# A change to a kernel

A Trainium2 kernel in Tile. Each change is traced through the code before it is run; then its result is given, and at the end why.

## The kernel

This version passes the check below. Parts that the changes do not touch are left out, as marked.

~~~python
import math
from contextlib import ExitStack
import concourse.bass as bass
import concourse.tile as tile
from concourse import mybir
from concourse.masks import make_identity
from concourse._compat import with_exitstack
F32 = mybir.dt.float32
BF16 = mybir.dt.bfloat16
I32 = mybir.dt.int32
AF = mybir.ActivationFunctionType
ALU = mybir.AluOpType
AX = mybir.AxisListType
PSUM = bass.MemoryType.PSUM
DRAM = bass.MemoryType.DRAM
P = 128
B, T, D = 2, 2048, 256
NT = B * T
NTILE = NT // P
ND = D // P
E, FF, K2, CAP = 8, 1024, 2, 640
NF = FF // P
NSLOT = E * CAP
LN_EPS = 1e-5
EXP_MIN = -87.33654
SKIP = 65536.0
NULL = K2 * NSLOT
PB = CAP // P
RW = D + 2
# ... lines 30 to 36 stand in the diff
W_B2 = W_2 + NF * D
WW = W_B2 + D
DI, DS, DTR, DC = 512, 16, 64, 4
NC = DI // P
TC = 512
NJ = TC // P
NCHUNK = NT // TC
RMS_EPS = 1.1920929e-07
PR = 2
NP = NC // PR
GROUPS = (4, 4, 8, 8, 8)
GT = max(GROUPS)
class Need:
    def __init__(self, pe=0.0, act=0.0, dve=0.0, pool=0.0, bank=0, free=0, after=None, sets=None,
                 late=0.0):
        us = {"pe": pe, "act": act, "dve": dve, "pool": pool}
        self.us = {e: t for e, t in us.items() if t}
        self.bank, self.free, self.sets, self.late = int(bank), free, sets, late
        self.after = None if after is None or after[1] < 0 else after
class Side:
# ... lines 57 to 60 left out
    def __init__(self):
        self.busy = dict.fromkeys(self.OWN, 0.0)
        self.banks = [0.0, 0.0]
        self.marks, self.chains = {}, []
    def begin(self, chain, at=0.0, rank=None):
        chain = [chain, None, at]
        self.chains.insert(len(self.chains) if rank is None else rank, chain)
        self.advance(chain)
    def mark(self, mark, at=None):
        self.marks[mark] = max(self.busy.values()) if at is None else at
    def did(self, **us):
        for e, t in us.items():
            self.busy[e] += t
    def advance(self, chain):
        need = next(chain[0], None)
        while need is not None and not isinstance(need, Need):
            self.begin(need, chain[2], 0)
            need = next(chain[0], None)
        chain[1] = need
        if need is None:
            self.chains.remove(chain)
    def start(self, chain):
        need, ready = chain[1], chain[2]
        if need.bank:
            ready = max(ready, min(self.banks))
        if need.after:
            ready = max(ready, self.marks[need.after])
        return ready, max([ready] + [self.busy[e] for e in need.us])
    def step(self, chain):
        need = chain[1]
        at = self.start(chain)[1]
        for e, us in need.us.items():
            self.busy[e] = at + us
        end = chain[2] = at + max(need.us.values(), default=0.0)
        if need.bank:
            self.banks.remove(min(self.banks))
        self.banks += [end] * need.free
        if need.sets:
            self.mark(need.sets, end + need.late)
        else:
            chain[2] += need.late
        self.advance(chain)
    def may(self, chain):
        need = chain[1]
        return need.bank <= len(self.banks) and (need.after is None or need.after in self.marks)
    def fits(self, chain, now):
        ready = self.start(chain)[0]
        return all(
            self.busy[e] <= now + self.BEHIND[e] and ready <= self.busy[e] + self.EARLY[e]
            for e in chain[1].us
        )
    def slot(self):
        for e, us in self.OWN.items():
            self.busy[e] = max(self.busy[e], self.busy["dve"] - self.OWN["dve"]) + us
        now = max(self.busy[e] - ahead for e, ahead in self.AHEAD.items())
        for e in self.busy:
            self.busy[e] = max(self.busy[e], now)
        go = True
        while go:
            go = False
            for chain in list(self.chains):
                if self.may(chain) and self.fits(chain, now):
                    self.step(chain)
                    go = True
    def until(self, mark):
        while mark[1] >= 0 and mark not in self.marks:
            self.step(min(filter(self.may, self.chains), key=lambda c: self.start(c)[1]))
def yield_from(steps):
    while True:
        try:
            next(steps)
        except StopIteration as end:
            return end.value
class Feed:
    def __init__(self, kernel, todo, data, pool, pre="", nids=8, nrows=4):
        self.nc, self.pool, self.pre = kernel.nc, pool, pre
        self.expert = kernel.ins["expert_in"], kernel.ins["expert_out"]
        self.idx, _, self.widx = todo
        self.lists, self.rows, _ = data
        self.nids, self.nrows = nids, nrows
        self.ids, self.xb = {}, {}
    def gather(self, out, src, idx, last):
        self.nc.gpsimd.indirect_dma_start(
            out=out, out_offset=None, in_=src,
            in_offset=bass.IndirectOffsetOnAxis(ap=idx, axis=0),
            bounds_check=last, oob_is_err=False,
        )
    def ids_of(self, u):
        if u not in self.ids:
            t = self.ids[u] = self.pool.tile(
                [P, UB], I32, tag=self.pre + "ids", name="ids", bufs=self.nids
            )
            for j in range(UB):
                self.gather(t[:, j : j + 1], self.lists[:, :], self.idx[:, u, j : j + 1], NULL)
    def rows_of(self, u):
        if u not in self.xb:
            t = self.xb[u] = self.pool.tile(
                [P, UB, RW], F32, tag=self.pre + "xb", name="xb", bufs=self.nrows
            )
            for j in range(UB):
                self.gather(
                    t[:, j, :], self.rows[:, :], self.ids[u][:, j : j + 1], self.rows.shape[0] - 1
                )
    def params_of(self, u, to):
        n = to.shape[1]
        parts = [to] if n < WW else [to[:, :W_2], to[:, W_2:]]
        for a in parts:
            src = self.expert[a.shape[1] != W_2]
            self.gather(a, src, self.widx[:, u : u + 1], E * P - 1)
class Kernel:
# ... lines 171 to 173 left out
    def setup(self):
# ... lines 175 to 177 left out
        self.keep = self.ctx.enter_context(self.tc.tile_pool(name="keep", bufs=1))
        self.wa = self.keep.tile([P, W_2], F32, tag="wa", name="wa")
        self.wb = self.keep.tile([P, WW - W_2], F32, tag="wb", name="wb")
        dp = self.ctx.enter_context(self.tc.tile_pool(name="scratch", bufs=1, space=DRAM))
# ... lines 182 to 187 left out
        self.before = const([P, P], "before")
# ... lines 189 to 206 left out
        self.marks = const([P, K2 * CAP // UN + 1], "marks")
        nc.gpsimd.iota(self.marks, pattern=[[UN, K2 * CAP // UN + 1]], base=0, channel_multiplier=0,
                       allow_small_or_imprecise_dtypes=True)
# ... lines 210 to 253 left out
        self.chan = const([P, NC, DC + 3], "chan")
# ... lines 255 to 274 left out
        self.rows = [
            dp.tile([n + 1, RW], F32, tag=f"rows{i}", name="rows") for i, n in enumerate(sizes)
        ]
        self.lists = [dp.tile([NULL + 1, 1], I32, tag=f"list{i}", name="lists") for i in range(3)]
        with self.tc.tile_pool(name="once", bufs=1) as once:
# ... lines 280 to 287 left out
        self.acc = dp.tile([NT, D], F32, tag="acc", name="acc")
    def tiles(self, rows, n=NJ):
# ... lines 290 to 293 left out
    def route(self, x, t0, pool, bank, rows, pair=None):
# ... lines 295 to 301 left out
        def psum(name, shape):
            ps, tag = bank(name)
            return ps.tile(shape, F32, tag=tag, name=name)
# ... lines 305 to 308 left out
        yield Need(dve=0.4)
# ... lines 310 to 312 left out
        yield Need(pool=1.6)
# ... lines 314 to 318 left out
        for j in range(n):
            yield Need(act=0.45)
            nc.scalar.activation(
                row[:, j, :D], x[:, j, :], AF.Identity,
                bias=nmr[:, j : j + 1], scale=rstd[:, j : j + 1],
# ... lines 324 to 335 left out
        for j0 in range(0, n, 4):
            xT = pool.tile([P, NC, 4 * P], F32, tag="r_xT", name="xT")[:, :ND, :]
            for k in range(ND):
                yield Need(pe=0.5, bank=1)
                tp = psum("tp", [P, 4, P])
# ... lines 341 to 376 left out
        yield Need(dve=0.4, act=0.2)
# ... lines 378 to 381 left out
        key = t("key")
# ... lines 383 to 404 left out
        yield Need(pe=0.4, bank=1)
# ... lines 406 to 423 left out
        yield Need(dve=2.0, free=1)
        tot = pp[:, 1, :].rearrange("p (q j) -> p q j", j=n)
        step, sums = t("step", [P, Q * n], bufs=1), t("sums", [P, Q * n], bufs=1)
# ... lines 427 to 449 left out
        at, late = t("at", W3), t("late", W3)
# ... lines 451 to 456 left out
    def enlist(self, t, bank, lo, at, t0):
        nc, n = self.nc, lo.shape[1]
        yield Need(dve=1.6)
# ... lines 460 to 467 left out
        yield Need(dve=0.6)
        nc.vector.tensor_tensor(eqb, tall(self.block, WN), wide(at, WN), ALU.is_equal)
        yield Need(pool=0.8)
# ... lines 471 to 474 left out
        yield Need(pool=0.8)
        nc.gpsimd.tensor_scalar(num[:, :, :, 1, :], eqb, self.part[:, 0:1], 1.0, ALU.mult, ALU.mult)
        yield Need(pe=0.8, bank=1)
        ps, tag = bank("ll")
# ... lines 479 to 485 left out
        yield Need(dve=0.5, free=1)
# ... lines 487 to 497 left out
    def store_list(self, pool, bank, to, none=NT):
        nc, n = self.nc, K2 * E * PB
        yield Need(pe=0.4, bank=1)
        ps, tag = bank("lists")
        lp = ps.tile([P, P], F32, tag=tag, name="lists")[:n, :]
        nc.tensor.transpose(lp, self.list.rearrange("p c b -> p (c b)"), self.ident)
        yield Need(dve=0.3, free=1)
# ... lines 505 to 517 left out
    def plan(self, t, M, kept, half, nu, off, size=MU):
        v = self.nc.vector
        V = nu.shape[1]
        WV, WE, WB = [P, M, V], [P, M, E], [P, M, UB]
# ... lines 522 to 529 left out
        yield Need(dve=0.8)
# ... lines 531 to 538 left out
        yield Need(dve=1.0)
# ... lines 540 to 549 left out
        yield Need(dve=1.0)
# ... lines 551 to 563 left out
        r, m, at, s = t("r", WB), [t(f"m{i}", WB) for i in range(4)], t("at", WB), t("s", WB)
# ... lines 565 to 570 left out
        yield Need(dve=1.0)
# ... lines 572 to 575 left out
        yield Need(dve=1.0)
        m0 = t("first", WB)
# ... lines 578 to 582 left out
    def fetches(self, t, name, eu, nwb, known=0):
        v, n = self.nc.vector, eu.shape[1]
        same, at, widx = t("same", [P, n]), t("at2", [P, n]), t(name, [P, n], I32)
# ... lines 586 to 592 left out
    def index(self, t, name, at, keep=None):
# ... lines 594 to 611 left out
    def scatter_add(self, dst, ids, y, last):
        self.nc.gpsimd.indirect_dma_start(
            out=dst, out_offset=bass.IndirectOffsetOnAxis(ap=ids, axis=0), in_=y, in_offset=None,
            bounds_check=last, oob_is_err=False, compute_op=ALU.add,
        )
    def units(self, lo, hi, todo, w, data, feed, pool, ps, then={}):
        nc = self.nc
        m0, acc = todo[1], data[2]
        ids, xb, xT, gate = feed.ids, feed.xb, {}, {}
        def transpose(u):
            if u >= hi:
                return
            tp = ps.tile([P, ND, UN], F32, tag="tp", name="tp", bufs=2)
# ... lines 625 to 629 left out
            xT[u] = pool.tile([P, ND, UN], F32, tag="xbT", name="xbT", bufs=2)
            nc.vector.tensor_copy(xT[u], tp)
            gate[u] = pool.tile([P, UB], F32, tag="gate", name="gate", bufs=3)
# ... lines 633 to 637 left out
        def hidden(u):
            w1, b1, _, _ = self.parts(w[u % NWB])
            h = pool.tile([P, NF, UN], F32, tag="h", name="h", bufs=2)
            for f in range(0, NF, 2):
                hp = ps.tile([P, 2, UN], F32, tag="hp", name="hp", bufs=3)
                self.into_hidden(hp, f, w1, xT[u])
                for q in range(2):
                    nc.scalar.activation(
                        h[:, f + q, :], hp[:, q, :], AF.Relu, bias=b1[:, f + q : f + q + 1]
                    )
            return h
        def finish(u, h):
            _, _, w2, b2 = self.parts(w[u % NWB])
            y = pool.tile([P, UB, D], F32, tag="y", name="y", bufs=3)
            for j in range(UB):
                yp = ps.tile([P, D], F32, tag="yp", name="yp", bufs=3)
                self.from_hidden(yp, j, w2, h)
                nc.vector.tensor_tensor(y[:, j, :], yp, b2, ALU.add)
                nc.vector.tensor_scalar_mul(y[:, j, :], y[:, j, :], gate[u][:, j : j + 1])
                self.scatter_add(acc[:, :], ids[u][:, j : j + 1], y[:, j, :], NT - 1)
        def fetch(u):
            if u < hi:
                feed.rows_of(u)
                feed.params_of(u, w[u % NWB])
        def fetch_ids(u):
            if u < hi:
                feed.ids_of(u)
# ... lines 665 to 675 left out
            transpose(u + 1)
            finish(u, h)
            fetch(u + NWB)
    def into_hidden(self, hp, f, w1, xT):
        for q in range(2):
            for k in range(ND):
                self.nc.tensor.matmul(
                    hp[:, q, :], lhsT=w1[:, k, (f + q) * P : (f + q + 1) * P],
                    rhs=xT[:, k, :], start=(k == 0), stop=(k == ND - 1),
                )
    def from_hidden(self, yp, j, w2, h):
        for f in range(NF):
            self.nc.tensor.matmul(
                yp, lhsT=h[:, f, j * P : (j + 1) * P], rhs=w2[:, f, :],
                start=(f == 0), stop=(f == NF - 1),
            )
    def bank(self):
        if not self.lone:
            return self.mm, "mm"
        self.spare = self.spare[1:] + self.spare[:1]
        return self.spare[-1]
    def spread_units(self, feed, m0, acc, last, pool, name, slots, known):
        nc = self.nc
        n = len(slots)
        wa, wb = self.wa, self.wb
        w1, b1, w2, b2 = self.parts(wa, wb)
        if not known:
            yield Need(pool=2.1, sets=(name + "ids", 0), late=3.0)
            feed.ids_of(0)
            yield Need(pool=1.0, sets=(name + "wa", 0), late=9.0)
            feed.params_of(0, wa)
            yield Need(pool=2.2, sets=(name + "rows", 0), late=3.5, after=(name + "ids", 0))
# ... lines 708 to 720 stand in the diff
                for j in range(UB):
                    nc.tensor.transpose(
# ... lines 723 to 776 stand in the diff
        return t
    def run_units(self, name, n, todo, more, w, data, feed, pool, then={}):
        tc = self.tc
        more = self.nc.values_load(more[0:1, 0:1], min_val=0, max_val=MU)
        with tc.tile_pool(name=f"{name}_eps", bufs=2, space=PSUM) as ps, tc.manual_schedule():
            self.units(0, n, todo, w, data, feed, pool, ps, then)
        with tc.If(more > 0):
            with tc.tile_pool(name=f"{name}_xps", bufs=2, space=PSUM) as ps:
                self.units(n, MU, todo, w, data, Feed(self, todo, data, feed.pool), pool, ps)
    def moe1(self):
        tc, nc = self.tc, self.nc
        v = nc.vector
        with ExitStack() as ctx:
            pool = ctx.enter_context(tc.tile_pool(name="m1", bufs=1))
            self.start_lists()
            with tc.tile_pool(name="m1_route", bufs=2) as rp, tc.tile_pool(
                name="m1_ps", bufs=2, space=PSUM
            ) as ps:
                x = [rp.tile([P, n, D], F32, tag=f"x{i}", name="x", bufs=1) for i, n in enumerate(GROUPS)]
                t0 = 0
                for i, n in enumerate(GROUPS):
# ... lines 798 to 804 left out
                for i, n in enumerate(GROUPS):
                    for _ in self.route(x[i], t0, rp, lambda tag: (ps, self.BANK[tag]), [self.rows[0]]):
                        pass
                    for j in range(0, n, 4):
                        nc.sync.dma_start(
                            out=self.tiles(self.acc, 4)[(t0 + j) // 4], in_=x[i][:, j : j + 4, :]
# ... lines 811 to 816 left out
            with tc.tile_pool(name="m1_lps", bufs=1, space=PSUM) as ps:
                for _ in self.store_list(pool, lambda tag: (ps, tag), self.lists[0]):
                    pass
            t, keep = self.scratch(pool), self.scratch(self.keep)
# ... lines 821 to 828 left out
            at, m0, eu, cu, _ = yield_from(self.plan(t, MU, kept, half, nu, off))
            over, o2, ok = t("over", [P, 1]), t("o2", [P, 1]), t("ok", [P, 1])
            v.tensor_scalar_add(over, cu[:, E - 1 : E], -float(NU_A))
            v.tensor_scalar_add(o2, cu[:, K2 * E - 1 :], -float(NU_A + NU_B))
            v.tensor_tensor(over, over, o2, ALU.max)
            v.tensor_scalar_max(over, over, 0.0)
            v.tensor_scalar(ok, over, 0.0, None, ALU.is_equal)
            more = t("more_i", [P, 1], I32)
            v.tensor_copy(more, over)
            todo = self.index(t, "idx", at), m0, self.fetches(t, "widx", eu, NWB, 1)
            rest = slice(NU_A, NU_A + NU_B)
            m0b = keep("m0b", [P, NU_B, UB])
            v.tensor_copy(m0b, m0[:, rest, :])
            self.rest = (
                self.index(keep, "idxb", at[:, rest, :], ok), m0b,
# ... lines 844 to 850 stand in the diff
                self.feed_b.params_of(0, self.wb)
            then = {NU_A - 4: begin_rest, NU_A - 2: lambda: self.feed_b.rows_of(0)}
            self.run_units("m1", NU_A, todo, more, w, data, Feed(self, todo, data, pool), pool, then)
    def room(self, tiles):
        free = [[a, 0] for a in tiles]
        def t(name, shape, dtype=F32):
            n = math.prod(shape[1:])
            a = next(a for a in free if a[1] + n <= a[0].shape[1])
            view = a[0][:, a[1] : a[1] + n]
            a[1] += n
            if len(shape) == 2:
                return view
            axes = " ".join(f"a{i}" for i in range(1, len(shape)))
# ... lines 864 to 866 left out
    def plan_half(self, pool):
        v = self.nc.vector
        keep = self.scratch(self.keep)
        t = self.room([pool.tile([P, NF * UN], F32, tag="e_h", name="room")])
        half = self.kept("half")
        yield from self.store_list(pool, lambda tag: (self.mm, "mm"), self.lists[1], NT // 2)
        tot, off = t("tot", [P, E]), t("off", [P, E])
        v.tensor_tensor(tot, half[:, :E], half[:, E:], ALU.add)
        nu = self.need(t, tot, "nu", ALU.is_ge, 1)
        v.tensor_scalar_mul(off, nu, 0.0)
        yield Need(dve=0.6)
        at, m0, eu, _, cx = yield from self.plan(t, NU_C, half, half, nu, off)
        yield Need(dve=1.0)
        done, d2 = keep("done", [P, E]), t("d2", [P, E])
        v.tensor_scalar(d2, cx, -1.0, float(NU_C), ALU.mult, ALU.add)
        v.tensor_scalar_max(d2, d2, 0.0)
        v.tensor_tensor(done, d2, nu, ALU.min)
        m0c = keep("m0c", [P, NU_C, UB])
        v.tensor_copy(m0c, m0)
        self.done = half, done
        self.todo = self.index(keep, "idxc", at), m0c, self.fetches(keep, "widxc", eu, 1)
        yield Need(dve=0.2, sets=("planned", 0))
    def plan_rest(self, pools):
        v, work = self.nc.vector, pools["work"]
        keep = self.scratch(self.keep)
        t = self.room([
            work.tile([P, n], F32, tag=tag, name="room")
            for tag, n in (("x", NJ * D), ("rT", ND * TC), ("xd", TC), ("th", TC))
        ])
        yield from self.store_list(pools["exp"], lambda tag: (self.mm, "mm"), self.lists[2])
        yield Need(dve=1.0)
# ... lines 898 to 903 left out
        at, m0, eu, cu, _ = yield from self.plan(t, MU, kept, half, nu, done, MU // 3)
# ... lines 905 to 911 left out
        todo = self.index(keep, "idxd", at), m0d, self.fetches(lasting, "widxd", eu, NWB, 1)
        data = self.lists[2], self.rows[1], self.out
        self.last = todo, data, Feed(self, todo, data, self.io)
        feed = self.last[2]
        yield Need(pool=4.2, late=3.0)
        feed.ids_of(0)
        feed.ids_of(1)
        yield Need(pool=3.2)
        feed.rows_of(0)
        feed.params_of(0, self.w0)
        yield Need(pool=4.2)
        feed.rows_of(1)
        feed.ids_of(2)
        yield Need(sets=("planned", 1))
    def moe2(self):
        todo, data, feed = self.last
        with self.tc.tile_pool(name="m2", bufs=1) as pool:
            w = self.other_experts(pool, self.w0)
            self.run_units("m2", NU_D, todo, self.more, w, data, feed, pool)
    def chunk_front(self, i, pools, ch, before):
        nc = self.nc
        pool, stp, ps, dr = pools["work"], pools["state"], pools["ps"], pools["dram"]
        W1 = [P, TC]
        v, g, act = nc.vector, nc.gpsimd, nc.scalar
        yield Need(late=2.5, after=("b", NU_B - 1 if i == NCHUNK // 2 else -1))
        x = pool.tile([P, NJ, D], F32, tag="x", name="x")
        nc.sync.dma_start(out=x, in_=self.tiles(self.acc)[i])
        def small(name, bufs=1):
# ... lines 940 to 945 left out
        yield Need(dve=0.4)
# ... lines 947 to 951 left out
        yield Need(pool=1.3)
        g.tensor_scalar(ms, mv[:, :, 1], LN_EPS, 1.0, ALU.add, ALU.mult)
        self.pow_half(rstd, ms)
        yield Need(pool=1.7)
# ... lines 956 to 959 left out
        yield Need(pool=1.0)
# ... lines 961 to 970 left out
        yield Need(after=("z", NC * i - 1))
        rT = yield from self.transpose_tokens(pool, ps, x, "rT")
        edge = ch["edge"] = stp.tile([P, NC, DC - 1], F32, tag="edge", name="edge")
        xc, xpad, cv, held = {}, {}, {}, {}
        ch["xc"], ch["zs"], ch["dt"], ch["dtu"] = xc, {}, {}, {}
        def pad(c):
            t = xpad[c] = pool.tile([P, TC + DC - 1], F32, tag="xpad", name="xpad", bufs=2)
            if before is None:
                g.memset(t[:, : DC - 1], 0.0)
            else:
                g.tensor_copy(t[:, : DC - 1], before["edge"][:, c, :])
            act.copy(t[:, DC - 1 :], held.pop(c))
            g.tensor_copy(edge[:, c, :], t[:, TC:])
        def conv(c, k0):
            if k0 == 0:
                cv[c] = ps.tile(W1, F32, tag="mm", name="cv_ps")
            for k in range(k0, k0 + 2):
                nc.tensor.matmul(
                    cv[c], lhsT=self.taps[:, c, k, :], rhs=xpad[c][:, k : k + TC],
                    start=(k == 0), stop=(k == DC - 1),
                )
        def silu(c):
            th = held[c, "th"] = pool.tile(W1, F32, tag="th", name="th")
            act.activation(cv[c], cv[c], AF.Identity, bias=self.half[:, c, DC : DC + 1])
            yield Need(act=0.6)
            act.activation(th, cv[c], AF.Tanh)
        def gated(c):
            xc[c] = pool.tile(W1, F32, tag="xc", name="xc", bufs=8)
            v.scalar_tensor_tensor(xc[c], held.pop((c, "th")), 1.0, cv.pop(c), ALU.add, ALU.mult)
        yield self.gates(i, pools, ch, rT)
        yield Need(pe=1.75, bank=1)
        held[0] = self.project(pools, rT, 0)
        for c in range(NC):
            yield Need(act=0.6, pool=0.4, free=1)
            pad(c)
            if c:
                yield Need(dve=0.68, free=1, after=("scan", NP * i + (c - 1) // PR - 4))
                gated(c - 1)
            yield Need(pe=1.75, bank=1)
            conv(c, 0)
            if c + 1 < NC:
                yield Need(pe=1.75, bank=1)
                held[c + 1] = self.project(pools, rT, c + 1)
            yield Need(pe=1.75)
            conv(c, 2)
            yield Need(act=0.6)
            yield from silu(c)
        yield Need(dve=0.68, free=1, after=("scan", NP * i + (NC - 1) // PR - 4))
        gated(NC - 1)
        NR = DTR + 2 * DS
        for c in range(NC):
            yield Need(pe=0.9, bank=c == 0)
            if c == 0:
                xp = ps.tile(W1, F32, tag="mm", name="x_ps")[:NR, :]
            nc.tensor.matmul(
                xp, lhsT=self.w_x[:, c, :], rhs=xc[c], start=(c == 0), stop=(c == NC - 1)
            )
        xd = pool.tile(W1, F32, tag="xd", name="xd")[:NR, :]
        yield Need(act=0.6, free=1, sets=("bc", i))
        act.copy(xd, xp)
        bc = ch["bc"] = dr.tile([2 * DS, TC], F32, tag="bc", name="bc")
        nc.sync.dma_start(out=bc[:, :], in_=xd[DTR:NR, :])
        yield self.log1p(i, pool, ch)
        for c in range(NC):
            yield Need(pe=0.9, bank=1)
            dp, bias = ps.tile(W1, F32, tag="mm", name="dt_ps"), self.chan[:, c, DC : DC + 1]
            nc.tensor.matmul(
                dp, lhsT=self.w_dt[:, c * P : (c + 1) * P], rhs=xd[:DTR, :], start=True, stop=True
            )
            yield Need(act=0.68, after=("scan", NP * i + c // PR - 2))
            if c % PR == 0:
                ch["dtu"][c // PR] = pool.tile([P, PR, TC], F32, tag="dtu", name="dtu", bufs=2)
            act.activation(ch["dtu"][c // PR][:, c % PR, :], dp, AF.Relu, bias=bias)
            yield Need(act=0.66)
            act.activation(dp, dp, AF.Abs, bias=bias)
            yield Need(act=0.6, free=1, sets=("ey", NC * i + c))
            ey = ch["dt"][c] = pool.tile(W1, F32, tag="dt", name="dt", bufs=4)
            act.activation(ey, dp, AF.Exp, scale=-1.0)
    def log1p(self, i, pool, ch):
        act, g, W1 = self.nc.scalar, self.nc.gpsimd, [P, TC]
        for c in range(NC):
            yield Need(act=0.63, after=("ey", NC * i + c))
            ey, rl = ch["dt"][c], ch["dtu"][c // PR][:, c % PR, :]
            if c == 0:
                act.preload_act_table_set("natural_log_exp_and_others")
            w1 = pool.tile(W1, F32, tag="w1", name="w1")
            act.activation(w1, ey, AF.Identity, bias=1.0)
            yield Need(pool=1.27)
            g.tensor_tensor(rl, rl, ey, ALU.add)
            yield Need(act=0.7)
            act.activation(w1, w1, AF.Identity, bias=self.minus)
            yield Need(act=0.63)
            act.activation(ey, ey, AF.Ln, bias=1.0)
            yield Need(pool=1.27)
            g.tensor_tensor(rl, rl, w1, ALU.subtract)
            yield Need(pool=1.27)
            g.tensor_tensor(ey, ey, rl, ALU.add)
            yield Need(pool=1.27, sets=("dt", NC * i + c))
            g.tensor_tensor(rl, ey, ch["xc"][c], ALU.mult)
    def gates(self, i, pools, ch, rT):
        nc, pool = self.nc, pools["work"]
        for c in range(NC):
            yield Need(pe=1.75, bank=1, after=("scan", NP * i + c // PR - 2))
            zp = self.project(pools, rT, NC + c)
            yield Need(act=0.6)
            th = pool.tile([P, TC], F32, tag="tz", name="tz")
            nc.scalar.activation(th, zp, AF.Tanh, scale=0.5)
            yield Need(dve=0.68, free=1, sets=("z", NC * i + c))
            zc = ch["zs"][c] = pool.tile([P, TC], F32, tag="zs", name="zs", bufs=4)
            nc.vector.scalar_tensor_tensor(zc, th, 1.0, zp, ALU.add, ALU.mult)
    def project(self, pools, rT, m):
        mp = pools["ps"].tile([P, TC], F32, tag="mm", name="in_ps")
        for k in range(ND):
            self.nc.tensor.matmul(
                mp, lhsT=self.w_in[:, k, m * P : (m + 1) * P], rhs=rT[:, k, :],
                start=(k == 0), stop=(k == ND - 1),
            )
        return mp
    def transpose_tokens(self, pool, ps, x, name):
        nc = self.nc
        xT = pool.tile([P, ND, TC], F32, tag=name, name=name)
        for k in range(ND):
            yield Need(pe=0.5, bank=1)
            tp = ps.tile([P, NJ, P], F32, tag="mm", name="tp")
# ... lines 1095 to 1099 left out
    def recurrence(self, pools, chunks, side):
        nc = self.nc
        sp, bcp, stp = pools["scan"], pools["bc"], pools["state"]
        W1 = [P, TC]
        order = [
            (i, p * PR + q, s) for i in range(NCHUNK) for p in range(NP) for s in range(DS)
            for q in range(PR)
        ]
        pairs = order[::PR]
        dA, db, bt, ct, y, h, hc = {}, {}, {}, {}, {}, {}, {}
        def load(n):
            if n < len(pairs):
                i, _, s = pairs[n]
                side.until(("bc", i))
                bt[n] = bcp.tile(W1, F32, tag="bt", name="bt")
                ct[n] = bcp.tile(W1, F32, tag="ct", name="ct", bufs=4)
# ... lines 1116 to 1118 left out
        def drive(k):
            if k < len(order):
                i, c, s = order[k]
                n, q = divmod(k, PR)
                if q == 0:
                    if s == 0:
                        side.until(("dt", NC * i + c + PR - 1))
# ... lines 1126 to 1128 left out
                db[k] = sp.tile(W1, F32, tag="db", name="db", bufs=4)
                nc.gpsimd.tensor_tensor(db[k], chunks[i]["dtu"][c // PR][:, q, :], bt[n], ALU.mult)
        def decay(k):
            if k < len(order):
                i, c, s = order[k]
                dA[k] = pools["dA"].tile(W1, F32, tag="dA", name="dA")
                nc.scalar.activation(
                    dA[k], chunks[i]["dt"][c], AF.Exp, scale=self.A[:, c, s : s + 1]
                )
        def scan(k):
            i, c, s = order[k]
            ch = chunks[i]
            if k % (NC * DS) == 0:
                ch["state"] = stp.tile([P, NC, DS], F32, tag="st", name="st")
            h[k] = pools["h"].tile(W1, F32, tag="h", name="h")
            nc.vector.tensor_tensor_scan(
                h[k], dA.pop(k), db.pop(k),
                chunks[i - 1]["state"][:, c, s : s + 1] if i % (T // TC) else 0.0,
                ALU.mult, ALU.add,
            )
# ... lines 1149 to 1155 stand in the diff
            if s == 0:
                y[c] = pools["yps"].tile(W1, F32, tag="y", name="y_ps")
            nc.tensor.matmul(y[c], lhsT=self.ident, rhs=hc.pop(k), start=(s == 0), stop=(s == DS - 1))
            side.did(pe=0.88)
        def gate(k):
            i, c, _ = order[k]
            ch = chunks[i]
            side.until(("out", i - 1))
            yc = ch["yc"][c] = pools["work"].tile(W1, F32, tag="yc", name="yc", bufs=4)
            nc.vector.scalar_tensor_tensor(
                yc, ch["xc"][c], self.chan[:, c, DC + 1 : DC + 2], y[c], ALU.mult, ALU.add
            )
            side.until(("z", NC * i + c))
            nc.gpsimd.tensor_tensor(yc, yc, ch["zs"][c], ALU.mult)
            side.did(dve=0.75, pool=1.27)
            if k % PR == PR - 1:
                side.mark(("scan", NP * i + c // PR))
        for k in range(3):
            drive(k)
        self.lone = False
        for k in range(2):
            decay(k)
        for k in range(len(order) + 1):
            if k < len(order):
                scan(k)
                decay(k + 2)
            if k:
                output(k - 1)
# ... lines 1184 to 1189 stand in the diff
    def chunk_tail(self, i, pools, ch):
        nc = self.nc
        pool, ps = pools["work"], pools["ps"]
        g, W1 = nc.gpsimd, [P, TC]
        y = ch["yc"]
        yield Need(late=2.5)
        x = pool.tile([P, NJ, D], F32, tag="xt", name="xt")
        nc.sync.dma_start(out=x, in_=self.tiles(self.acc)[i])
        yield Need(after=("scan", NP * i + NP - 1))
        def pairs(lhs, w, name, out, add):
            for j in range(0, NJ, 2):
                for q in range(2):
                    yield Need(pe=1.75, bank=q == 0)
                    if q == 0:
                        op = ps.tile([P, 2, D], F32, tag="mm", name=name)
                    for c in range(NC):
                        nc.tensor.matmul(
                            op[:, q, :], lhsT=lhs(c)[:, (j + q) * P : (j + q + 1) * P],
                            rhs=w[:, c, :], start=(c == 0), stop=(c == NC - 1),
                        )
                yield Need(dve=0.68, free=1)
                nc.vector.tensor_tensor(out[:, j : j + 2, :], add[:, j : j + 2, :], op, ALU.add)
        u = v = pool.tile([P, NJ, RW], F32, tag="r_row", name="v")[:, :, :D]
        for j in range(NJ):
            yield Need(act=0.45)
            nc.scalar.activation(
                u[:, j, :], x[:, j, :], AF.Identity,
                bias=ch["nmr"][:, j : j + 1], scale=ch["rstd"][:, j : j + 1],
            )
        yield from pairs(lambda c: y[c], self.w_out, "out_ps", v, u)
        yield Need(sets=("out", i))
        ss = pool.tile([P, NJ], F32, tag="ss", name="ss")
        sq = pool.tile([P, D], F32, tag="sq", name="sq")
# ... lines 1223 to 1227 left out
        yield Need(pool=1.3)
        g.tensor_scalar(t, ss, 1.0 / D, RMS_EPS, ALU.mult, ALU.add)
        self.pow_half(rn, t)
        g.tensor_tensor(x, x, v, ALU.add)
        for j in range(NJ):
            yield Need(act=0.45)
            nc.scalar.mul(v[:, j, :], v[:, j, :], rn[:, j : j + 1])
        rvT = yield from self.transpose_tokens(pool, ps, v, "rvT")
        hm = pool.tile([P, NC, TC], F32, tag="r_xT", name="hm")
        for c in range(NC):
            yield Need(pe=1.75, bank=1)
            fp = ps.tile(W1, F32, tag="mm", name="fc_ps")
            for k in range(ND):
                nc.tensor.matmul(
                    fp, lhsT=self.w_fc[:, k, c * P : (c + 1) * P], rhs=rvT[:, k, :],
                    start=(k == 0), stop=(k == ND - 1),
                )
            yield Need(act=0.6, free=1)
            nc.scalar.activation(hm[:, c, :], fp, AF.Relu)
            yield Need(act=0.6)
            nc.scalar.activation(hm[:, c, :], hm[:, c, :], AF.Square)
        yield from pairs(lambda c: hm[:, c, :], self.w_pr, "pr_ps", x, x)
        nc.sync.dma_start(out=self.tiles(self.out)[i], in_=x)
        yield Need()
        half = i < NCHUNK // 2
        to = self.rows[1:] if half else self.rows[1:2]
        if i % 2 == 0:
            self.pair = {}
# ... lines 1256 to 1262 stand in the diff
        tc = self.tc
        with ExitStack() as ctx:
            def pool(name, bufs, **kw):
                return ctx.enter_context(tc.tile_pool(name=f"mb_{name}", bufs=bufs, **kw))
            short = ExitStack()
            def aside(name, bufs):
                tp = tc.tile_pool(name=f"mb_{name}", bufs=bufs, side="right")
                return short.enter_context(tp)
            pools = {
                "scan": aside("scan", 2),
                "bc": aside("bc", 2),
                "work": pool("work", 1),
                "exp": pool("exp", 1),
                "state": pool("state", 2),
                "ps": pool("ps", 2, space=PSUM),
                "yps": pool("yps", 2, space=PSUM),
                "dA": pool("dA", 2, space=PSUM),
                "h": pool("h", 2, space=PSUM),
                "dram": pool("dram", 2, space=DRAM),
            }
            self.lone = True
            self.spare = [(pools["dA"], "dA"), (pools["h"], "h")]
            chunks = [{"yc": {}} for _ in range(NCHUNK)]
            self.mm = pools["ps"]
            def before(i):
                return chunks[i - 1] if i % (T // TC) else None
            self.start_lists()
            with tc.manual_schedule():
                side = Side()
                side.begin(
                    step for i in range(NCHUNK)
                    for step in self.chunk_front(i, pools, chunks[i], before(i))
                )
# ... lines 1296 to 1308 stand in the diff
        acc = self.acc[:, :]
        yield from self.spread_units(
            self.feed_b, self.rest[1], acc, NT - 1, pools["exp"], "b", slots, True
# ... lines 1312 to 1318 stand in the diff
            feed, self.todo[1], data[2], NT // 2 - 1, pools["exp"], "c", slots, False
        )
@with_exitstack
def macaron_kernel(ctx: ExitStack, tc: tile.TileContext, ins: dict, out: bass.AP):
    k = Kernel(ctx, tc, ins, out)
    k.setup()
    k.moe1()
    k.mamba()
    k.moe2()
def layouts(inputs):
    import numpy as np
    a = {k[3:]: np.asarray(v) for k, v in inputs.items()}
    at = {k[5:]: v for k, v in a.items() if k.startswith("attn_")}
    ff = {k[4:]: v for k, v in a.items() if k.startswith("ffn_")}
    per_channel = [at["conv_w"], at["dt_proj_b"][:, None], at["D"][:, None], at["conv_b"][:, None]]
    per_expert = [
        ff["W1"].reshape(E, ND, P, FF).transpose(0, 2, 1, 3).reshape(E, P, ND * FF),
        ff["b1"].reshape(E, NF, P).transpose(0, 2, 1),
        ff["W2"].reshape(E, NF, P, D).transpose(0, 2, 1, 3).reshape(E, P, NF * D),
        np.broadcast_to(ff["b2"][:, None, :], (E, P, D)),
    ]
    laid = {
# ... lines 1341 to 1348 left out
        "chan": np.concatenate(per_channel, 1).reshape(NC, P, DC + 3).transpose(1, 0, 2),
# ... lines 1350 to 1354 left out
    return {k: np.ascontiguousarray(v) for k, v in laid.items()}
def kernel(**inputs):
    import concourse.bacc as bacc
    from concourse.bass_utils import run_bass_kernel_spmd
    nc = bacc.Bacc("TRN2", target_bir_lowering=False, num_devices=1)
    arrays, args = {}, {}
    for name, a in layouts(inputs).items():
# ... lines 1362 to 1369 left out
~~~

## The check

Each version is built for the chip and then run in the instruction-level simulator with its race detector on. The run must end, and the outputs must be finite and agree with the reference within bounds. A version can fail by a data race, a semaphore race, a deadlock, NaN or inf, wrong values, a read of memory that it has not written, or a refusal by the build. The simulator fills memory that was never written with NaN and refuses most reads of bytes that still belong to an earlier tile. Tile gives a tile its slot at its first write; tiles of one tag take their slots in the order in which the code first writes them, while other ready work may be reordered; a deadlock over slots is found when the kernel is built. The race detector takes semaphore waits and drains, with what follows from them, as order. Queue order serves between TensorE's matmuls and transposes, except in the row-tile case below; on another engine it does not order a compute instruction's write after an earlier compute instruction's read, whatever the distance. It also counts as data races, when nothing orders them, two engines on one PSUM bank and 32-partition quadrant, reads included; two matmuls from different row tiles of one tiling mode into one bank and quadrant; and two Pool instructions in which different Q7 cores both read or both write the same 16 partitions, the cores being counted from each operand's start partition. A wait on an engine's compute instruction covers its earlier compute instructions. Most reads of SBUF or PSUM bytes last written under another tensor's name are refused, padding included.

## Change 1, to the kernel above

~~~diff
--- before.py
+++ after.py
@@ -30,7 +30,7 @@
 UN = 256
 UB = UN // P
 MU = K2 * NT // UN + E - 1
-NU_A, NU_B, NU_C, NU_D = 26, 6, 10, 22
+NU_A, NU_B, NU_C, NU_D = 29, 3, 6, 26
 NWB = 3
 W_B1 = ND * FF
 W_2 = W_B1 + NF
@@ -708,13 +708,13 @@
             feed.rows_of(0)
             yield Need(pool=1.0, sets=(name + "wb", 0), late=9.0)
             feed.params_of(0, wb)
-        for u, slot in enumerate(slots):
-            def at(what):
-                return None if known and u == 0 else (name + what, u)
-            yield Need(after=("slot", slot))
+        def at(what, u):
+            return None if known and u == 0 else (name + what, u)
+        xT, gate = {}, {}
+        def turn(u):
             lone = self.lone
-            yield Need(pe=0.62, bank=not lone, after=at("rows"))
-            ids, xb = feed.ids[u], feed.xb[u]
+            yield Need(pe=0.62, bank=not lone, after=at("rows", u))
+            xb = feed.xb[u]
             ps, tag = self.bank()
             tp = ps.tile([P, ND, UN], F32, tag=tag, name="e_tp")
             for k in range(ND):
@@ -723,54 +723,64 @@
                         tp[:, k, j * P : (j + 1) * P], xb[:, j, k * P : (k + 1) * P], self.ident
                     )
             yield Need(dve=0.69, free=not lone)
-            xT = pool.tile([P, ND, UN], F32, tag="e_xT", name="e_xT")
-            nc.vector.tensor_copy(xT, tp)
+            xT[u] = pool.tile([P, ND, UN], F32, tag="e_xT", name="e_xT", bufs=2)
+            nc.vector.tensor_copy(xT[u], tp)
             yield Need(pool=0.5)
-            gate = pool.tile([P, UB], F32, tag="e_gate", name="gate", bufs=2)
-            nc.gpsimd.tensor_tensor(gate, xb[:, :, D + 1], m0[:, u, :], ALU.mult)
-            nc.gpsimd.tensor_tensor(gate, gate, xb[:, :, D], ALU.add)
+            gate[u] = pool.tile([P, UB], F32, tag="e_gate", name="gate", bufs=3)
+            nc.gpsimd.tensor_tensor(gate[u], xb[:, :, D + 1], m0[:, u, :], ALU.mult)
+            nc.gpsimd.tensor_tensor(gate[u], gate[u], xb[:, :, D], ALU.add)
+        def put(u, yp, lone):
+            yield Need(dve=0.69, free=not lone)
+            y = pool.tile([P, UB, D], F32, tag="e_y", name="e_y")
+            nc.vector.tensor_tensor(
+                y, yp, b2.unsqueeze(1).to_broadcast([P, UB, D]), ALU.add
+            )
+            for j in range(UB):
+                yield Need(act=0.45)
+                nc.scalar.mul(y[:, j, :], y[:, j, :], gate[u][:, j : j + 1])
+            for j in range(UB):
+                yield Need(pool=1.65, sets=(name, u) if j == UB - 1 else None, late=4.0)
+                self.scatter_add(acc, feed.ids[u][:, j : j + 1], y[:, j, :], last)
+        for u, slot in enumerate(slots):
+            yield Need(after=("slot", slot))
+            if u == 0:
+                yield from turn(0)
             if u + 1 < n:
                 yield Need(pool=2.1, sets=(name + "ids", u + 1), late=3.0)
                 feed.ids_of(u + 1)
             h = pool.tile([P, NF, UN], F32, tag="e_h", name="e_h")
             for f in range(0, NF, 2):
                 lone = self.lone
-                yield Need(pe=1.8, bank=not lone, after=at("wa"))
+                yield Need(pe=1.8, bank=not lone, after=at("wa", u))
                 ps, tag = self.bank()
                 hp = ps.tile([P, 2, UN], F32, tag=tag, name="e_hp")
-                self.into_hidden(hp, f, w1, xT)
+                self.into_hidden(hp, f, w1, xT[u])
                 if not lone:
                     yield Need(act=0.9, free=1)
                 for q in range(2):
                     nc.scalar.activation(
                         h[:, f + q, :], hp[:, q, :], AF.Relu, bias=b1[:, f + q : f + q + 1]
                     )
+                if f == 2 and u + 1 < n:
+                    yield Need(
+                        pool=2.2, sets=(name + "rows", u + 1), late=3.5, after=(name + "ids", u + 1)
+                    )
+                    feed.rows_of(u + 1)
             if u + 1 < n:
                 yield Need(pool=1.0, sets=(name + "wa", u + 1), late=9.0)
                 feed.params_of(u + 1, wa)
-                yield Need(pool=2.2, sets=(name + "rows", u + 1), late=3.5, after=(name + "ids", u + 1))
-                feed.rows_of(u + 1)
+                yield from turn(u + 1)
             lone = self.lone
             for j in range(UB):
-                yield Need(pe=3.6, bank=j == 0 and not lone, after=at("wb"))
+                yield Need(pe=3.6, bank=j == 0 and not lone, after=at("wb", u))
                 if j == 0:
                     ps, tag = self.bank()
                     yp = ps.tile([P, UB, D], F32, tag=tag, name="e_yp")
                 self.from_hidden(yp[:, j, :], j, w2, h)
-            yield Need(dve=0.69, free=not lone)
-            y = pool.tile([P, UB, D], F32, tag="e_y", name="e_y")
-            nc.vector.tensor_tensor(
-                y, yp, b2.unsqueeze(1).to_broadcast([P, UB, D]), ALU.add
-            )
+            yield put(u, yp, lone)
             if u + 1 < n:
                 yield Need(pool=1.0, sets=(name + "wb", u + 1), late=9.0)
                 feed.params_of(u + 1, wb)
-            for j in range(UB):
-                yield Need(act=0.45)
-                nc.scalar.mul(y[:, j, :], y[:, j, :], gate[:, j : j + 1])
-            yield Need(pool=3.3, sets=(name, u), late=4.0)
-            for j in range(UB):
-                self.scatter_add(acc, ids[:, j : j + 1], y[:, j, :], last)
     def scratch(self, pool):
         def t(name, shape, dtype=F32):
             return pool.tile(shape, dtype, tag=f"p_{name}", name=name)
@@ -844,7 +854,7 @@
                 self.fetches(keep, "widxb", eu[:, rest], 1),
             )
             data = self.lists[0], self.rows[0], self.acc
-            self.feed_b = Feed(self, self.rest, data, self.keep, "e_", 3, 2)
+            self.feed_b = Feed(self, self.rest, data, self.keep, "e_", 4, 2)
             def begin_rest():
                 self.feed_b.ids_of(0)
                 self.feed_b.params_of(0, self.wa)
@@ -1149,7 +1159,7 @@
             nc.scalar.copy(ch["state"][:, c, s : s + 1], h[k][:, TC - 1 :])
         def output(k):
             i, c, s = order[k]
-            t = hc[k] = sp.tile(W1, F32, tag="hc", name="hc", bufs=6)
+            t = hc[k] = sp.tile(W1, F32, tag="hc", name="hc", bufs=5)
             nc.vector.tensor_tensor(t, h.pop(k), ct[k // PR], ALU.mult)
             if k % (PR * DS) < PR and k >= PR:
                 gate(k - PR)
@@ -1184,6 +1194,7 @@
             drive(k + 3)
             side.mark(("slot", k))
             side.slot()
+            if k % 64 == 63: print('LATE--', k//64, round(max(side.busy.values())))
         self.lone = True
         for k in range(len(order) - PR, len(order)):
             gate(k)
@@ -1256,7 +1267,7 @@
         yield from self.route(x, i * NJ, pool, lambda tag: (ps, "mm"), to, self.pair)
         yield Need(sets=("routed", i))
         if i == NCHUNK // 2 - 1:
-            yield from self.plan_half(pools["exp"])
+            yield self.plan_half(pools["exp"])
         if i == NCHUNK - 1:
             yield from self.plan_rest(pools)
     def mamba(self):
@@ -1296,13 +1307,14 @@
                 side.begin(
                     step for i in range(NCHUNK) for step in self.chunk_tail(i, pools, chunks[i])
                 )
-                side.begin(self.beside(pools), rank=0)
+                side.begin(self.beside(pools))
                 self.recurrence(pools, chunks, side)
                 short.close()
                 self.io = self.ctx.enter_context(tc.tile_pool(name="m2_io", bufs=1, side="right"))
                 self.w0 = self.first_expert(self.io)
                 side.until(("planned", 1))
                 side.until(("c", NU_C - 1))
+                print("FIN", {e:round(v,1) for e,v in side.busy.items()}, "FOM", round(max(side.busy.values())-14.6*(NU_B+NU_C),1), NU_B, NU_C)
     def beside(self, pools):
         chunk = NC * DS
         slots = [chunk * (u - 3) // 2 for u in range(NU_B)]
@@ -1312,7 +1324,7 @@
         )
         yield Need(after=("planned", 0))
         data = self.lists[1], self.rows[2], self.out[: NT // 2, :]
-        feed = Feed(self, self.todo, data, self.keep, "e_", 3, 2)
+        feed = Feed(self, self.todo, data, self.keep, "e_", 4, 2)
         slots = [chunk * (NCHUNK - 1) + 16 * u for u in range(NU_C)]
         slots = [min(k, chunk * NCHUNK - 1) for k in slots]
         yield from self.spread_units(
~~~

### Trace

1. Hunks in order.
- Constants: NU_A 26→29, NU_B 6→3, NU_C 10→6, NU_D 22→26.
- `at` takes `u`; `xT`, `gate` become dicts; the transpose part becomes generator `turn(u)`.
- Tag `e_xT` gets bufs=2, `e_gate` bufs 2→3. The bias add, gate multiply and scatter move into generator `put`. `rows_of(u+1)` moves to f == 2, `turn(u+1)` comes before `from_hidden(u)`. `yield put(u, yp, lone)` stands before `params_of(u + 1, wb)`. Touches `wb`, `e_y`, `e_h`, PSUM tags `mm`, `dA`, `h`, marks `(name, u)`.
- `feed_b` and the "c" feed: nids 3→4 (tag `e_ids`).
- Tag `hc` bufs 6→5.
- Two prints at build time.
- `yield from self.plan_half` becomes `yield self.plan_half`.
- `beside` loses `rank=0`.

2. How is `yield put(...)` handled? In `advance`: `while need is not None and not isinstance(need, Need): self.begin(need, chain[2], 0); need = next(chain[0], None)`. `begin` inserts put at rank 0 and advances it to its first `yield Need(dve=0.69, free=not lone)`; the `tensor_tensor` that reads `b2` is not yet traced. The parent then advances to `yield Need(pool=1.0, sets=(name + "wb", u + 1), late=9.0)`; `params_of(u + 1, wb)` is not yet traced either. Two chains now exist, and nothing (`after`) ties the second to the first.

3. Why the order matters. `b2` comes from `self.parts(wa, wb)`; `W_B2 = W_2 + NF * D`, so b2 lies in `wb`. Tile derives dependencies from trace order. If the gather into `wb` for unit u+1 is traced before put's add, the add reads unit u+1's expert bias, fully synchronised, with no race. In the old code the add was traced before the gather by construction.

4. Order inside `slot`. The spawn happens during `self.step(chain)` within `for chain in list(self.chains)`; neither new need is seen until the next pass. There put is first (rank 0), the parent later. Each must pass `fits`: `busy[e] <= now + BEHIND[e]` and `ready <= busy[e] + EARLY[e]`. Put tests dve, the parent tests pool, both with the same `ready`, the end of the 3.6 PE step. BEHIND and EARLY are in lines left out. The printed lines permit put to fail on dve while the parent fits on pool. `slot` adds `OWN["dve"]` each time and the VectorE carries the scan and the `hc` multiply every k.

5. Order inside `until`. It picks `min(..., key=lambda c: self.start(c)[1])`. Put starts at max(ready, busy dve), the parent at max(ready, busy pool). A tie goes to put, first in the list; the parent wins only if dve is busy beyond ready and beyond pool. After a 3.6 PE step, ready usually dominates, which favours put.

6. Where units run. "b" slots: chunk = 64, slots = 64·(u−3)//2 = −96, −64, −32. All negative, so `after` becomes None. `chunk_front` for i = 4 waits on `("b", 2)`. With `rank=0` gone, `beside` is last; b units are stepped partly inside `until(("dt", ..))`, and then in slots. The inversion chance arises at u = 0, 1. "c" slots: 448, 464, 480, 496, 511, 511 (512 and 528 clipped). Inversions possible at u = 0..4; those after the loop run under `until(("planned", 1))`, alongside chunk 7's tail, which has dve needs. Seven chances in all.

7. Effect of an inversion. `fetches` computes `same`, and the gather has `bounds_check=last, oob_is_err=False`; the names suggest a skipped fetch when the expert repeats, but those lines are left out. If u and u+1 share an expert, either order gives the same b2. With experts differing, y gets the wrong bias, finite. Units of 256 rows against expert loads near 1024 give several units per expert in the full plan; in the half plan about 512 per expert, so about two units each, and experts change often. The size of b2 is not shown.

8. PSUM bank bookkeeping. `free=not lone` in put returns the bank that `bank=j == 0 and not lone` took. `turn(u+1)` takes a bank and frees it before `yp` is taken; `hp` is freed each f. The unit chain and put hold at most one bank each. In lone mode `bank()` rotates `dA`, `h`, two bufs each: yp in one tag, unread until put steps. The parent's next uses are four `hp` and one `tp`: alternating, the yp tag gets its second tile at hp f=2 and its third at hp f=6. If put's add were traced after that, hp f=6 would wait on yp's release, with the add on VectorE not behind anything dependent on hp f=6 unless `xT[u+2]` copy came first. Under `until`, put's start is no later than the parent's chain of PE steps, so put goes earlier. Closed.

9. Tag lifetimes. `e_xT`: xT[u+1] written after all into_hidden(u); two bufs suffice. `e_gate`: gate[u+1] live, gate[u+2] in unit u+1, three bufs cover put(u) pending; gate[u+3] needs put(u) done, and put(u+1) must write `e_y` (bufs=1) after it. `e_ids` 4: ids[u] read by put(u) scatter, ids[u+2] written in unit u+1; reuse at u+4. `e_xb` 2: xb[u] consumed in turn(u) before rows_of(u+2). Could put(u+1), rank 0, overtake put(u) on `e_y`? A whole unit (over 14 µs PE) lies between; put takes about 0.7+0.9+1.65+4+1.65. Unlikely.

10. `late=4.0` on j = 0 has `sets=None`, so it only delays the chain. Mark `(name, u)` is set when j = 1 is stepped, and `advance` traces the scatter immediately. `("b", 2)` marks only unit 2; units 0, 1 scatters are earlier by step 9.

11. `yield self.plan_half` lets chunk 4's tail run alongside. plan_half reads `self.kept("half")` at spawn, then `store_list` transposes `self.list` after `yield Need(pe=0.4, bank=1)`. Chunk 5's enlist must add to `self.list` much later (pairs close at odd i), after scans of chunk 4 and 5; the transpose at rank 0 precedes it. `room` uses tag `e_h`, bufs=1; b units have ended since front 4 required `("b", 2)`, and c waits on `("planned", 0)`. Closed.

12. Capacity. NU_A+NU_B = 32 as before, NU_C+NU_D = 32 as before; the overflow `If` covers the rest. `then` keys 25, 27 are below 29. SBUF grows 2048 B (`e_xT`) and shrinks 2048 B (`hc`). `hc[k]` is consumed by its matmul in `output`, so five bufs suffice.

13. Weighing. No race, slot cycle or space fault follows from the lines. The riskiest access is put's read of `b2` against `params_of(u + 1, wb)`: Tile orders them, but in whichever order the scheduler traces them, and rank 0 in `begin` favours put without tying them. Seven chances, several in slot mode with two independent `fits` tests, make one inversion with differing experts somewhat more likely than none. Forecast: finite wrong values, with a pass as the close alternative.

Verdict before the run: it gives wrong values (chance of passing: 44 in 100).

### Result

The version deadlocked.

~~~text
DeadlockException: Deadlock detected!
Tile h_5095 (needed by I-5096, InstTensorScalarPtr from kernel.py::1154) is waiting for a slot of tag 'h' (without tag= or offset=, a tile's tag is its name) of pool 'mb_h' (bufs=2); all of that tag's slots are held by e_yp_5026, h_5088.
Tile bt_5141 (needed by I-5143, InstDMACopy from kernel.py::1127) is waiting for a slot of tag 'bt' (without tag= or offset=, a tile's tag is its name) of pool 'mb_bc' (bufs=2); all of that tag's slots are held by bt_5077, bt_5104.
Tile db_5124 (needed by I-5125, InstTensorTensor from kernel.py::1140) is waiting for a slot of tag 'db' (without tag= or offset=, a tile's tag is its name) of pool 'mb_scan' (bufs=4); all of that tag's slots are held by db_5075, db_5081, db_5093, db_5108.
If the tiles on a line above must be live at the same time, raise bufs= for their tag or give some of them another tag.
  line 1379, in kernel: with tile.TileContext(nc) as tc:
~~~

## Trying a fix

`h_5095`, written by the scan at line 1154, finds both `h` slots held by `e_yp_5026` and `h_5088`. `h_5088` is likely h[0], which `output(0)` reads only after `scan(1)`. `e_yp_5026` came from `self.bank()` while `lone` was true, uncounted. `drive(0)` stops at its marks, `lone` turns false, and the tile's reader, the add in `put`, is traced behind `scan(1)` on VectorE. The bt and db lines follow. Removing `rank=0` and splitting off `put` moved the add past the switch. All "b" slots are negative, so finishing "b" before the switch leaves no borrowed tile or stale `lone`; a drain of one tile would leave the latter. The same untied add may also follow `params_of(u + 1, wb)`; a mark orders it.

~~~diff
--- before.py
+++ after.py
@@ -731,5 +731,5 @@
             nc.gpsimd.tensor_tensor(gate[u], gate[u], xb[:, :, D], ALU.add)
         def put(u, yp, lone):
-            yield Need(dve=0.69, free=not lone)
+            yield Need(dve=0.69, free=not lone, sets=(name + "add", u))
             y = pool.tile([P, UB, D], F32, tag="e_y", name="e_y")
             nc.vector.tensor_tensor(
@@ -780,5 +780,7 @@
             yield put(u, yp, lone)
             if u + 1 < n:
-                yield Need(pool=1.0, sets=(name + "wb", u + 1), late=9.0)
+                yield Need(
+                    pool=1.0, sets=(name + "wb", u + 1), late=9.0, after=(name + "add", u)
+                )
                 feed.params_of(u + 1, wb)
     def scratch(self, pool):
@@ -1183,4 +1185,5 @@
         for k in range(3):
             drive(k)
+        side.until(("b", NU_B - 1))
         self.lone = False
         for k in range(2):
~~~

No "b" tile remains in `dA` or `h` when decays and scans begin, and the "c" units start only after `("planned", 0)`. Lone units need no counted bank, so the wait can end; chunk 1's front may run further ahead, held by its scan marks. The add now precedes the next bias load. Left-out lines, a late `put` among rotating lone tiles, and spawned `plan_half` remain risks. A pass is more likely than not. Chance of passing: 70 in 100.

The patched version passed the check.

The run confirms that the build now ends and the check passes; the patched version was not run on a chip. The patch cures the fault but adds more order than needed: it traces all "b" work, scatters included, before the first `decay`, and gives up its interleaving with the first slots. Emptying only borrowed tiles, `e_tp` in `turn` included, would be narrower, but would also have to deal with a stale `lone`. "Removing `rank=0` and splitting off `put` moved the add" is inference: the old parent also yielded before that add. The `(name + "add", u)` hunk was not tested alone.

## Why change 1 failed

The deciding rule comes from the code and the message: under `tc.manual_schedule()`, a borrowed tile's reader has to be traced ahead of the lender's own write, on the same engine, that needs every slot of the tag. `scan(k)` writes `h[k]` before `output(k - 1)` reads `h[k - 1]`, so the recurrence needs both `h` slots. The passing kernel lends them in the same way, and no printed line guards it; likely only its modelled timing did.

On a chip. The build stops while the instructions are being ordered, so no program exists and nothing reaches a chip.

The trace in hindsight. Step 8 reached the right tags and closed wrongly. It counted only "The parent's next uses" of the yp tag and missed the scan's own tiles: `self.spare` holds `(pools["h"], "h")`, the tag of `h[k]` in `scan`. Its argument "Under `until`, put's start is no later" assumes that `until` runs until put is stepped, but `until` stops as soon as its mark is set. Step 6 had already noted that b units run partly under `until` "and then in slots", so a unit can straddle `self.lone = False`. Whether one does depends on timing values that are left out.

Step 8's claim that hp f=6 "would wait on yp's release" is also wrong: here hp f=6 would have to wait for a release only if both slots of its tag were held, and hp f=2 frees the second slot once its activations have read it. Step 13's "No race, slot cycle or space fault follows" was false as to the slot cycle, which the printed lines permit. The counts in step 6 hold, and so do the unit counts in step 12; its SBUF sum leaves out the small extra buffers of `e_gate` and `e_ids`.

The build stopped before the `b2` against `wb` inversion could show, so no run tells whether it would have occurred. The lines permit it, as steps 2 and 3 say. The patched version excludes it: `params_of(u + 1, wb)` now waits in the trace for the mark of put's add.

To carry over. When, under `tc.manual_schedule()`, one phase borrows slots of a pool tag that a later phase needs in full, and a change delays or reorders the reader of a borrowed tile, check that every such reader is traced before the later phase needs all of that tag's slots.
